# A change to a kernel

A Trainium2 kernel in Tile for eight cores. Each change is traced through the code before it is run; then its result is given, and at the end why.

## The inputs

From the reference program:

~~~python
kernel_name = 'mk_flamingo_gated_d1_seqx_r4_59e8da'
~~~

The reference program's inputs, by name, type and shape, before any split over the cores:

~~~text
x: bfloat16 [4, 512, 512]
fside_BxS2xS2_0: bfloat16 [4, 512, 512]
ctx_1024: bfloat16 [4, 512, 256]
g_xattn: bfloat16 [1]
g_ffn: bfloat16 [1]
L0_ffn_gate_w: bfloat16 [16, 512]
L0_ffn_w_gate: bfloat16 [16, 512, 352]
L0_ffn_w_up: bfloat16 [16, 512, 352]
L0_ffn_w_down: bfloat16 [16, 352, 512]
L0_ffn_ws_gate: bfloat16 [512, 704]
L0_ffn_ws_up: bfloat16 [512, 704]
L0_ffn_ws_down: bfloat16 [704, 512]
~~~

## The kernel

This version passes the check below. Parts that the changes do not touch are left out, as marked.

~~~python
import concourse.bass as bass
from concourse import mybir
from concourse.libnrt import ArmIdentity, get_dma_mask_from_physical
F32 = mybir.dt.float32
BF = mybir.dt.bfloat16
F16 = mybir.dt.float16
I32 = mybir.dt.int32
U32 = mybir.dt.uint32
ALU = mybir.AluOpType
AF = mybir.ActivationFunctionType
AX = mybir.AxisListType
E = mybir.EngineType
GROUPS = [list(range(8))]
CORES = ("core_a", "core_b", "hbm")
PAIRS = ("core_a", "core_b")
EPS = 1e-6
LN_EPS = 1e-5
MAGIC = 1536.0
BIG = 2048.0
ROWS = 2304
MCH = [(0, 128), (128, 128), (256, 96)]
SCH = [(0, 128), (128, 128), (256, 128), (384, 128), (512, 128), (640, 64)]
def input_shard_spec():
    return {
        "x": (PAIRS, "hbm", None),
        "fside_BxS2xS2_0": (PAIRS, None, None),
        "ctx_1024": (PAIRS, None, None),
        "L0_ffn_w_gate": (CORES, None, None),
        "L0_ffn_w_up": (CORES, None, None),
        "L0_ffn_w_down": (CORES, None, None),
    }
def kernel(tc, ins, outs):
    nc = tc.nc
    V, S, G, T = nc.vector, nc.scalar, nc.gpsimd, nc.tensor
    x_in, w_in, dw_in = ins["x"], ins["fside_BxS2xS2_0"], ins["ctx_1024"]
    out = outs[0]
    phys = {ArmIdentity(k, n=128).logical: k for k in range(128)}
    def after(ins_, *events):
        for e in events:
            tc.add_manual_dep(
                ins_.ins, e.ins.name,
                mybir.DependencyInfo(mybir.DependencyClass.Sync, mybir.DependencyReason.DATA),
                reason="load order",
            )
        return ins_
    with (
        tc.sbuf_pool(name="const", bufs=1) as cp,
        tc.sbuf_pool(name="wts", bufs=1) as wp,
        tc.sbuf_pool(name="work", bufs=1) as sp,
        tc.sbuf_pool(name="rot", bufs=2) as rp,
        tc.psum_pool(name="ps", bufs=7) as pp,
        tc.psum_pool(name="fin", bufs=1) as fp,
        tc.manual_schedule(engines={E.PE, E.Activation, E.DVE, E.Pool, E.SP}),
    ):
        def st(shape, dt=F32, name=None, pool=None, **k):
            return (pool or sp).tile(shape, dt, name=name, **k)
        def ps(shape, dt=F32):
            return pp.tile(shape, dt, name="ps", tag="ps")
        def fl(t):
            return t[:].rearrange("p a b -> p (a b)")
        pid = nc.partition_id()
        x_sb = st([128, 2, 512], BF, "x_sb", wp)
        for j in range(2):
            nc.sync.dma_start(out=x_sb[:, j], in_=x_in[0, j * 128:(j + 1) * 128])
        w_sb = st([128, 4, 512], BF, "w_sb", wp)
        for c in range(2):
            nc.sync.dma_start(out=w_sb[:, 2 * c:2 * c + 2], in_=w_in[0, 256 * c:256 * c + 256].rearrange("(c p) d -> p c d", p=128))
        dw_sb = st([128, 4, 256], BF, "dw_sb", wp)
        nc.sync.dma_start(out=dw_sb[:], in_=dw_in[0].rearrange("(c p) i -> p c i", p=128))
        gw_sb = st([16, 512], BF, "gw_sb", wp)
        nc.sync.dma_start(out=gw_sb[:], in_=ins["L0_ffn_gate_w"][:, :])
        gx_sb = st([128, 2], BF, "gx_sb", wp)
        nc.sync.dma_start(out=gx_sb[:, 0:1], in_=ins["g_xattn"][:].rearrange("(o k) -> o k", o=1).broadcast_to([128, 1]))
        nc.sync.dma_start(out=gx_sb[:, 1:2], in_=ins["g_ffn"][:].rearrange("(o k) -> o k", o=1).broadcast_to([128, 1]))
        xg = nc.dram_tensor("xg", [2560, 528], BF)
        yp = nc.dram_tensor("yp", [ROWS, 512], BF)
        e255d = nc.dram_tensor("e255d", [16, 512], BF)
        amx_all = st([128, 8, 8], F32, "amx_all")
        ama_all = st([128, 8, 4], F32, "ama_all")
        m_all = st([128, 8, 32], F16, "m_all")
        parts = [st([128, 8, 256], BF, f"parts{q}") for q in range(4)]
        fin_all = [st([128, 8, 256], BF, f"fin_all{q}") for q in range(4)]
        zero = st([128, 1056], BF, "zero", cp)
        V.memset(zero[:, 0:512], 0.0)
        lneps = st([128, 1], F32, "lneps", cp)
        V.memset(lneps[:], LN_EPS)
        warm = st([128, 1], F32, "warm", cp)
        def table(f):
            S.activation(warm[:], lneps[:], f)
        table(AF.Sqrt)
        iota_i = st([128, 128], I32, "iota_i", cp)
        G.iota(iota_i[:], pattern=[[1, 128]], base=0, channel_multiplier=0)
        col_i = st([128, 1], I32, "col_i", cp)
        G.iota(col_i[:], pattern=[[0, 1]], base=0, channel_multiplier=1)
        iota_f = st([128, 128], F32, "iota_f", cp)
        V.tensor_copy(iota_f[:], iota_i[:])
        col = st([128, 1], F32, "col", cp)
        V.tensor_copy(col[:], col_i[:])
        id32 = st([128, 128], F32, "id32", cp)
        V.tensor_scalar(out=id32[:], in0=iota_f[:], scalar1=col[:], scalar2=None, op0=ALU.is_equal)
        idb = st([128, 128], BF, "idb", cp)
        V.tensor_copy(idb[:], id32[:])
        id16 = st([128, 128], F16, "id16", cp)
        S.copy(id16[:], id32[:])
        hot = fp.tile([128, 512], F32, name="hot")
        def heat(n, cols=512):
            for _ in range(n):
                T.matmul(hot[:, 0:cols], zero[:, 0:128], zero[:, 0:cols], start=True, stop=True)
        heat(6)
        cc_ctx = tc.collective(
            replica_groups=GROUPS, sems=15,
            shared_outs=[amx_all[:], ama_all[:], xg[:, :], m_all[:], e255d[:, :]]
            + [t[:] for t in parts] + [t[:] for t in fin_all],
        )
        with cc_ctx as cc:
            sems = cc.sems
            def send(i, dst, src, **kind):
                return cc.remote_dma_broadcast_einops(dst, src, remote_sem=sems[i], **kind)
            def bcast(i, dst, src, **kind):
                inc = send(i, dst, src, **kind)
                return cc.wait_inc(sems[i], inc, acquire=[dst])
            def stats(src, j, mv):
                b6 = rp.tile([128, 6], F32, name="b6")
                V.bn_stats(out=b6[:], in_=src)
                V.bn_aggr(out=mv[:, j], in_=b6[:])
            def rowbc(colt, n, b=None, lo=0):
                b = b or ps([128, n, 128])
                for c in range(n):
                    T.transpose(b[:, lo + c], colt[:, lo + c:lo + c + 1].broadcast_to([128, 128]), id32[:])
                return b
            utri = st([128, 128], F16, "utri", cp)
            G.tensor_scalar(out=utri[:], in0=iota_f[:], scalar1=col[:], scalar2=None, op0=ALU.is_gt)
            ones = st([128, 128], F16, "ones", cp)
            G.memset(ones[:], 1.0)
            nbig = st([128, 128], F16, "nbig", cp)
            G.tensor_scalar(out=nbig[:], in0=id32[:], scalar1=-BIG, scalar2=None, op0=ALU.mult)
            ut32 = st([32, 32], F16, "ut32", cp)
            G.tensor_copy(ut32[:], utri[0:32, 0:32])
            G.memset(ut32[0:16, 16:32], 0.0)
            vi = st([128, 16], I32, "vi", cp)
            G.iota(vi[:].rearrange("p (r j) -> p r j", j=2), pattern=[[128, 8], [1280, 2]], base=-1024, channel_multiplier=1)
            vc = st([128, 16], F32, "vc", cp)
            G.tensor_copy(vc[:], vi[:])
            di = st([128, 2], I32, "di", cp)
            G.iota(di[:], pattern=[[128, 2]], base=0, channel_multiplier=1)
            dump = st([128, 2], F32, "dump", cp)
            G.tensor_copy(dump[:], di[:])
            prevm = st([128, 64], F16, "prevm", cp)
            G.memset(prevm[:], 0.0)
            for r in range(1, 8):
                G.memset(prevm[:, r * 8:r * 8 + r], 1.0)
            iotaL = st([128, 128, 16], F16, "iotaL", cp)
            def iota_part(i):
                G.tensor_scalar(out=iotaL[:, 32 * i:32 * i + 32], in0=iota_i[:, 32 * i:32 * i + 32].unsqueeze(2).broadcast_to([128, 32, 16]), scalar1=-BIG, scalar2=None, op0=ALU.add)
            iota_part(0)
            iota_part(1)
            mv = st([128, 2, 2], F32, "mv")
            sd = st([128, 2], F32, "sd")
            rs = st([128, 2], F32, "rs")
            xn = st([128, 2, 512], F32, "xn")
            ax = st([128, 2, 512], F32, "ax")
            aw = st([128, 4, 512], BF, "aw")
            amx = st([128, 2, 4], F32, "amx")
            for j in range(2):
# ... lines 165 to 167 left out
            for j in range(2):
                V.reciprocal(rs[:, j:j + 1], sd[:, j:j + 1])
                V.tensor_scalar(out=xn[:, j], in0=x_sb[:, j], scalar1=mv[:, j, 0:1], scalar2=rs[:, j:j + 1], op0=ALU.subtract, op1=ALU.mult)
                p = ps([128, 4, 128])
                for c in range(4):
                    T.transpose(p[:, c], xn[:, j, c * 128:(c + 1) * 128], id32[:])
                pT.append(p)
            heat(4)
            for c in range(2):
                S.activation(aw[:, 2 * c:2 * c + 2], w_sb[:, 2 * c:2 * c + 2], AF.Abs)
            ta = st([128, 2, 512], BF, "ta")
            V.tensor_tensor(out=ta[:, 0], in0=aw[:, 0], in1=aw[:, 1], op=ALU.max)
            V.tensor_reduce(out=amx[:, 0], in_=pT[0][:], axis=AX.X, op=ALU.max, apply_absolute_value=True)
            V.tensor_reduce(out=amx[:, 1], in_=pT[1][:], axis=AX.X, op=ALU.max, apply_absolute_value=True)
            got1 = bcast(0, amx_all[:], fl(amx), repeat="R p f -> S p R f")
            G.memset(zero[:, 512:1056], 0.0)
            iota_part(2)
            for j in range(2):
                S.activation(ax[:, j], xn[:, j], AF.Abs)
            adw = st([128, 4, 256], BF, "adw")
            S.activation(adw[:], dw_sb[:], AF.Abs)
            t1w = st([128, 512], BF, "t1w")
            V.tensor_tensor(out=ta[:, 1], in0=aw[:, 2], in1=aw[:, 3], op=ALU.max)
            V.tensor_tensor(out=t1w[:], in0=ta[:, 0], in1=ta[:, 1], op=ALU.max)
            def colmax_t(t, n):
                p = ps([128, n, 128], BF)
                for c in range(n):
                    T.transpose(p[:, c], t[:, c * 128:(c + 1) * 128], idb[:])
                return p
            def colmax(p, n, name):
                m = st([128, n], F32, name + "m")
                V.tensor_reduce(out=m[:], in_=p[:], axis=AX.X, op=ALU.max)
                m1 = st([128, n], F32, name + "m1")
                V.tensor_scalar(out=m1[:], in0=m[:], scalar1=EPS, scalar2=None, op0=ALU.max)
                r = st([128, n], F32, name + "r")
                V.reciprocal(r[:], m1[:])
                return r
            gwc = st([16, 512], F32, "gwc", cp)
            gsum = st([16, 1], F32, "gsum", cp)
            gmean = st([16, 1], F32, "gmean", cp)
            gwT = st([128, 4, 16], F32, "gwT", cp)
            cp_ = colmax_t(t1w, 4)
            gjunk = st([16, 512], BF, "gjunk", cp)
            S.activation(gjunk[:], gw_sb[:], AF.Copy, accum_out=gsum[:])
            wr = colmax(cp_, 4, "cw")
            heat(6)
            wsg = st([128, 4, 704], BF, "wsg", wp)
            after(nc.sync.dma_start(out=wsg[:], in_=ins["L0_ffn_ws_gate"].rearrange("(c p) i -> p c i", p=128)), got1)
            wsu = st([128, 4, 704], BF, "wsu", wp)
            nc.sync.dma_start(out=wsu[:], in_=ins["L0_ffn_ws_up"].rearrange("(c p) i -> p c i", p=128))
            wg, wu, wd = [], [], []
            for k in range(2):
                a = st([128, 4, 352], BF, f"wg{k}", wp)
                nc.sync.dma_start(out=a[:], in_=ins["L0_ffn_w_gate"][k].rearrange("(c p) i -> p c i", p=128))
                b = st([128, 4, 352], BF, f"wu{k}", wp)
                nc.sync.dma_start(out=b[:], in_=ins["L0_ffn_w_up"][k].rearrange("(c p) i -> p c i", p=128))
                c = st([128, 3, 512], BF, f"wd{k}", wp)
                nc.sync.dma_start(out=c[:, 0:2], in_=ins["L0_ffn_w_down"][k, 0:256].rearrange("(c p) h -> p c h", p=128))
                nc.sync.dma_start(out=c[0:96, 2], in_=ins["L0_ffn_w_down"][k, 256:352])
                wg.append(a); wu.append(b); wd.append(c)
            wsd = st([128, 6, 512], BF, "wsd", wp)
            nc.sync.dma_start(out=wsd[:, 0:5], in_=ins["L0_ffn_ws_down"][0:640].rearrange("(c p) h -> p c h", p=128))
            nc.sync.dma_start(out=wsd[0:64, 5], in_=ins["L0_ffn_ws_down"][640:704])
            def smooth(al, n, wr, name):
                pm = st([128, n], F32, name + "pm")
                V.tensor_reduce(out=pm[:], in_=al[:, bass.ds((pid // 2) * 2, 2)].rearrange("p r (j c) -> p c r j", c=n), axis=AX.XY, op=ALU.max)
                q = st([128, n], F32, name + "q")
                V.scalar_tensor_tensor(out=q[:], in0=pm[:], scalar=EPS, in1=wr[:], op0=ALU.max, op1=ALU.mult)
                s = st([128, n], F32, name + "s")
                S.activation(s[:], q[:], AF.Sqrt)
                s2 = st([128, n], F32, name + "s2")
                V.tensor_scalar(out=s2[:], in0=s[:], scalar1=EPS, scalar2=None, op0=ALU.max)
                r = st([128, n], F32, name + "r")
                V.reciprocal(r[:], s2[:])
                return s2, r
            s1, r1 = smooth(amx_all, 4, wr, "sm1")
            sb = rowbc(s1, 4)
            sb2 = rowbc(s1, 4)
            rb = rowbc(r1, 4)
            heat(6)
            sbS = st([128, 512], F32, "sbS")
            rbS = st([128, 512], F32, "rbS")
            def scales(rm, sc, inv):
                V.tensor_scalar(out=sc, in0=rm, scalar1=EPS, scalar2=1.0 / 127.0, op0=ALU.max, op1=ALU.mult)
                V.reciprocal(inv, sc)
            def rowmax(mag, row, acc, n):
                junk = rp.tile([128, n], BF, name=f"junk{n}")
                V.tensor_tensor_reduce(out=junk[:], in0=mag, in1=row, scale=1.0, scalar=0.0, op0=ALU.mult, op1=ALU.max, accum_out=acc)
            def quant(src, inv, nk, eng=None):
                q = rp.tile([128, nk * 128], F16, name=f"q{nk}{eng is V}")
                if eng is V:
                    V.tensor_scalar(out=q[:], in0=src, scalar1=inv, scalar2=MAGIC, op0=ALU.mult, op1=ALU.add)
                else:
                    S.activation(q[:], src, AF.Copy, scale=inv, bias=MAGIC)
                p = ps([128, nk, 128], F16)
                for k in range(nk):
                    T.transpose(p[:, k], q[:, k * 128:(k + 1) * 128], id16[:])
                return p
            def evac(eng, dst, p):
                if eng is S:
                    S.activation(dst, p[:], AF.Copy, bias=-MAGIC)
                else:
                    V.tensor_scalar(out=dst, in0=p[:], scalar1=-MAGIC, scalar2=None, op0=ALU.add)
            ws = st([128, 4, 512], F32, "ws")
            xs = st([128, 2, 512], F32, "xs")
            wm = st([128, 4], F32, "wm")
            xm = st([128, 2], F32, "xm")
            wsc = st([128, 4], F32, "wsc")
            winv = st([128, 4], F32, "winv")
            xsc = st([128, 2], F32, "xsc")
            xinv = st([128, 2], F32, "xinv")
            wqT = st([128, 4, 512], BF, "wqT")
            xqT = st([128, 4, 256], BF, "xqT")
            wscb_p = None
            V.tensor_tensor(out=ws[:, 0], in0=w_sb[:, 0], in1=fl(sb), op=ALU.mult)
            S.copy(sbS[:], fl(sb2))
            S.copy(rbS[:], fl(rb))
            for c in (3, 2):
                G.tensor_tensor(out=ws[:, c], in0=w_sb[:, c], in1=sbS[:], op=ALU.mult)
            for j in range(2):
                G.tensor_tensor(out=xs[:, j], in0=xn[:, j], in1=rbS[:], op=ALU.mult)
            iota_part(3)
            G.tensor_scalar(out=gmean[:], in0=gsum[:], scalar1=1.0 / 512.0, scalar2=None, op0=ALU.mult)
            G.tensor_scalar(out=gwc[:], in0=gw_sb[:], scalar1=gmean[:], scalar2=None, op0=ALU.subtract)
            def w_mul(c):
                V.tensor_tensor(out=ws[:, c], in0=w_sb[:, c], in1=fl(sb), op=ALU.mult)
            def w_max(c):
                rowmax(aw[:, c], fl(sb), wm[:, c:c + 1], 512)
            def x_max(j):
                rowmax(ax[:, j], fl(rb), xm[:, j:j + 1], 512)
            def sc_(rm, sc):
                V.tensor_scalar(out=sc, in0=rm, scalar1=EPS, scalar2=1.0 / 127.0, op0=ALU.max, op1=ALU.mult)
            w1_ = lambda t, c: t[:, c:c + 1]
            wq = lambda c: wqT[:, :, c * 128:(c + 1) * 128]
            xq = lambda j: xqT[:, :, j * 128:(j + 1) * 128]
            w_max(0); w_mul(1)
            sc_(w1_(wm, 0), w1_(wsc, 0))
            w_max(1)
            V.reciprocal(w1_(winv, 0), w1_(wsc, 0))
            p0 = quant(ws[:, 0], w1_(winv, 0), 4)
            heat(1)
            w_max(3)
            sc_(w1_(wm, 1), w1_(wsc, 1))
            w_max(2)
            V.reciprocal(w1_(winv, 1), w1_(wsc, 1))
            p1 = quant(ws[:, 1], w1_(winv, 1), 4)
            heat(1)
            sc_(wm[:, 2:4], wsc[:, 2:4])
            x_max(0)
            V.reciprocal(winv[:, 2:4], wsc[:, 2:4])
            p3 = quant(ws[:, 3], w1_(winv, 3), 4)
            heat(1)
            evac(V, wq(0), p0)
            sc_(w1_(xm, 0), w1_(xsc, 0))
            p2 = quant(ws[:, 2], w1_(winv, 2), 4)
            heat(1)
            x_max(1)
            V.reciprocal(w1_(xinv, 0), w1_(xsc, 0))
            px0 = quant(xs[:, 0], w1_(xinv, 0), 4)
            heat(1)
            sc_(w1_(xm, 1), w1_(xsc, 1))
            evac(V, wq(1), p1)
            V.reciprocal(w1_(xinv, 1), w1_(xsc, 1))
            px1 = quant(xs[:, 1], w1_(xinv, 1), 4)
            evac(V, wq(3), p3)
            wscb_p = rowbc(wsc, 4)
            evac(S, wq(2), p2)
            table(AF.Silu)
            evac(V, xq(0), px0)
            evac(V, xq(1), px1)
            d2 = st([128, 2, 256], BF, "d2")
            V.tensor_tensor(out=d2[:], in0=adw[:, 0:2], in1=adw[:, 2:4], op=ALU.max)
            d1 = st([128, 256], BF, "d1")
            V.tensor_tensor(out=d1[:], in0=d2[:, 0], in1=d2[:, 1], op=ALU.max)
            wscb = st([128, 512], F32, "wscb")
            S.copy(wscb[:], fl(wscb_p))
            tg = st([128, 2], F32, "tg", cp)
            S.activation(tg[:], gx_sb[:], AF.Tanh)
            a = st([128, 2, 256], F32, "a")
            aa = st([128, 2, 256], F32, "aa")
            ama = st([128, 2, 2], F32, "ama")
            hp = []
            for j in range(2):
                h = ps([128, 512])
                for k in range(4):
                    T.matmul(h[:], xqT[:, k, j * 128:(j + 1) * 128], wqT[:, k], start=(k == 0), stop=(k == 3))
                hp.append(h)
            dcp = colmax_t(d1, 2)
            pg = ps([128, 4, 16])
            for c in range(4):
                T.transpose(pg[:, c], gwc[:, c * 128:(c + 1) * 128], id32[0:16, 0:16])
            heat(2)
            hs = [st([128, 512], F32, f"hs{j}") for j in range(2)]
            sg = [st([128, 256], F32, f"sg{j}") for j in range(2)]
            for j in range(2):
                for half in range(2):
                    cs = slice(256 * half, 256 * half + 256)
                    V.scalar_tensor_tensor(out=hs[j][:, cs], in0=hp[j][:, cs], scalar=xsc[:, j:j + 1], in1=wscb[:, cs], op0=ALU.mult, op1=ALU.mult)
                    if half == 0:
                        S.activation(sg[j][:], hs[j][:, 0:256], AF.Silu)
            pa = []
            for j in range(2):
                V.tensor_tensor(out=a[:, j], in0=sg[j][:], in1=hs[j][:, 256:512], op=ALU.mult)
                p = ps([128, 2, 128])
                for c in range(2):
                    T.transpose(p[:, c], a[:, j, c * 128:(c + 1) * 128], id32[:])
                pa.append(p)
            for j in range(2):
                V.tensor_reduce(out=ama[:, j], in_=pa[j][:], axis=AX.X, op=ALU.max, apply_absolute_value=True)
            got2 = bcast(1, ama_all[:], fl(ama), repeat="R p f -> S p R f")
            table(AF.Sqrt)
            S.copy(gwT[:], pg[:])
            dr = colmax(dcp, 2, "cd")
            heat(6)
            for j in range(2):
                S.activation(aa[:, j], a[:, j], AF.Abs)
            after(nc.sync.dma_start(out=xg[1024:1280].rearrange("(p j) d -> p (j d)", j=2), in_=zero[:]), got2)
            nc.sync.dma_start(out=yp[:, :].rearrange("(q p j) d -> p q (j d)", p=128, j=2), in_=zero[:, 0:1024].unsqueeze(1).broadcast_to([128, 9, 1024]))
            s3, r3 = smooth(ama_all, 2, dr, "sm2")
            sdb = rowbc(s3, 2)
            rdb = rowbc(r3, 2)
            sdb2 = rowbc(s3, 2)
            heat(4)
            sdS = st([128, 256], F32, "sdS")
            rdS = st([128, 256], F32, "rdS")
            ds_ = ws[:, 0:2].rearrange("p a (b c) -> p (a b) c", b=2)
            as_ = st([128, 2, 256], F32, "as_")
            dm = st([128, 4], F32, "dm")
            am = st([128, 2], F32, "am")
            dsc = st([128, 4], F32, "dsc")
            dinv = st([128, 4], F32, "dinv")
# ... lines 399 to 402 left out
            aqT = st([128, 2, 256], BF, "aqT")
            V.tensor_tensor(out=ds_[:, 0:2], in0=dw_sb[:, 0:2], in1=fl(sdb).unsqueeze(1).broadcast_to([128, 2, 256]), op=ALU.mult)
            S.copy(rdS[:], fl(rdb))
            S.copy(sdS[:], fl(sdb2))
            G.tensor_tensor(out=as_[:], in0=a[:], in1=rdS[:].unsqueeze(1).broadcast_to([128, 2, 256]), op=ALU.mult)
            for c in (2, 3):
                G.tensor_tensor(out=ds_[:, c], in0=dw_sb[:, c], in1=sdS[:], op=ALU.mult)
            dq = lambda c: dqT[:, :, c * 128:(c + 1) * 128]
            def d_max(c):
                rowmax(adw[:, c], fl(sdb), w1_(dm, c), 256)
            def a_max(j):
                rowmax(aa[:, j], fl(rdb), w1_(am, j), 256)
            d_max(0)
            d_max(1)
            a_max(0)
            sc_(dm[:, 0:2], dsc[:, 0:2])
            a_max(1)
            V.reciprocal(dinv[:, 0:2], dsc[:, 0:2])
            pd = []
            for c in range(2):
                pd.append(quant(ds_[:, c], w1_(dinv, c), 2))
                heat(1)
            d_max(2)
            V.tensor_scalar(out=dst[:, 0:2], in0=dsc[:, 0:2], scalar1=tg[:, 0:1], scalar2=None, op0=ALU.mult)
            sc_(am[:], asc[:])
            d_max(3)
            V.reciprocal(ainv[:], asc[:])
            sc_(dm[:, 2:4], dsc[:, 2:4])
            evac(V, dq(0), pd[0])
            V.reciprocal(dinv[:, 2:4], dsc[:, 2:4])
            V.tensor_scalar(out=dst[:, 2:4], in0=dsc[:, 2:4], scalar1=tg[:, 0:1], scalar2=None, op0=ALU.mult)
            dscb_p = rowbc(dst, 2)
            pq = [quant(as_[:, j], w1_(ainv, j), 2, V) for j in range(2)]
            evac(V, dq(1), pd[1])
            dscb = st([128, 512], F32, "dscb")
            for c in range(2, 4):
                pd.append(quant(ds_[:, c], w1_(dinv, c), 2))
            dscb_q = ps([128, 2, 128])
            for c in range(2):
                T.transpose(dscb_q[:, c], dst[:, 2 + c:3 + c].broadcast_to([128, 128]), id32[:])
            for j in range(2):
                evac(V, aqT[:, :, j * 128:(j + 1) * 128], pq[j])
            evac(S, dq(2), pd[2])
            evac(V, dq(3), pd[3])
            S.copy(dscb[:, 0:256], fl(dscb_p))
            S.copy(dscb[:, 256:512], fl(dscb_q))
            x1 = st([128, 2, 512], F32, "x1")
            x1T = xs[:].rearrange("p j (c q) -> p j c q", c=4)
            m8 = st([128, 2, 8], F32, "m8")
            i8 = st([128, 2, 8], U32, "i8")
# ... lines 453 to 461 left out
            for j in range(2):
                y = ps([128, 512])
                for k in range(2):
                    T.matmul(y[:], aqT[:, k, j * 128:(j + 1) * 128], dqT[:, k], start=(k == 0), stop=(k == 1))
                yp_.append(y)
            for j in range(2):
                V.scalar_tensor_tensor(out=t1[:, j], in0=yp_[j][:], scalar=asc[:, j:j + 1], in1=dscb[:], op0=ALU.mult, op1=ALU.mult)
            G.tensor_tensor(out=x1[:, 1], in0=t1[:, 1], in1=x_sb[:, 1], op=ALU.add)
            V.tensor_tensor(out=x1[:, 0], in0=t1[:, 0], in1=x_sb[:, 0], op=ALU.add)
            heat(2)
            lg = ps([128, 2, 16])
            hiT = st([128, 4, 256], BF, "hiT")
            o12 = st([128, 2, 2, 16], F32, "o12")
# ... lines 475 to 477 left out
            def gather_x(j):
                return send(3, xg[1280 * j:1280 * j + 1024, 0:512].rearrange("(r p) d -> r p d", r=8), xb[:, j], repeat="R p f -> S R p f", local_sem=sems[14])
            px = []
            for j in range(2):
                p = ps([128, 4, 128])
                for c in range(4):
                    T.transpose(p[:, c], x1[:, j, c * 128:(c + 1) * 128], id32[:])
                px.append(p)
                heat(1)
            S.copy(x1T[:, 0, 0:2], px[0][:, 0:2])
            stats(x1[:, 0], 0, mv2)
            S.activation(sd2[:, 0:1], mv2[:, 0, 1:2], AF.Sqrt, bias=lneps[:])
            S.copy(x1T[:, 0, 2:4], px[0][:, 2:4])
            V.reciprocal(rs2[:, 0:1], sd2[:, 0:1])
            V.tensor_scalar(out=xb[:, 0], in0=x1[:, 0], scalar1=mv2[:, 0, 0:1], scalar2=rs2[:, 0:1], op0=ALU.subtract, op1=ALU.mult)
            inc = gather_x(0)
            stats(x1[:, 1], 1, mv2)
            S.copy(x1T[:, 1], px[1][:])
            S.activation(sd2[:, 1:2], mv2[:, 1, 1:2], AF.Sqrt, bias=lneps[:])
            V.reciprocal(rs2[:, 1:2], sd2[:, 1:2])
            table(AF.Exp)
            V.tensor_scalar(out=nrs[:], in0=rs2[:], scalar1=-1.0, scalar2=None, op0=ALU.mult)
            V.tensor_tensor(out=nm2[:], in0=mv2[:, :, 0], in1=nrs[:], op=ALU.mult)
            S.activation(xb[:, 1], x1[:, 1], AF.Identity, bias=nm2[:, 1:2], scale=rs2[:, 1:2])
            for j in range(2):
                for c in range(4):
                    T.matmul(lg[:, j], x1T[:, j, c], gwT[:, c], start=(c == 0), stop=(c == 3))
            heat(2)
            for j in range(2):
# ... lines 507 to 521 left out
            for j in range(2):
                ex = rp.tile([128, 16], F32, name="ex")
# ... lines 524 to 531 left out
            def up_mm(wt, xT, o, n):
                p = ps([128, 256])
                for k in range(4):
                    T.matmul(p[0:n], wt[:, k, o:o + n], xT[:, k], start=(k == 0), stop=(k == 3))
                return p
            def up_act(dst, pgt, put, n):
                gs = rp.tile([128, 256], F32, name="gs")
                S.activation(gs[0:n], pgt[0:n], AF.Silu)
                V.tensor_tensor(out=dst, in0=gs[0:n], in1=put[0:n], op=ALU.mult)
            def up_piece(wt_g, wt_u, xT, dst, o, n):
                up_act(dst, up_mm(wt_g, xT, o, n), up_mm(wt_u, xT, o, n), n)
            def shared(m):
                o, n = SCH[m]
                up_piece(wsg, wsu, hiT, aS[0:n, m], o, n)
# ... lines 546 to 570 left out
            R = st([128, 2, 16, 2], F16, "R")
            G.tensor_tensor(out=R[:, :, :, 1], in0=vc[:].unsqueeze(1).broadcast_to([128, 2, 16]), in1=ge[:], op=ALU.mult)
            G.tensor_tensor(out=R[:, :, :, 0], in0=vc[:].unsqueeze(1).broadcast_to([128, 2, 16]), in1=R[:, :, :, 1], op=ALU.subtract)
            L = st([128, 2, 128, 16], F16, "L")
# ... lines 575 to 577 left out
            xe = st([128, 2, 2, 528], BF, "xe")
            cc.wait_inc(sems[3], inc, acquire=[xg[:, :]])
            pi = [ps([128, 32, 2]) for k in range(2)]
            def slots(k, i):
                V.tensor_tensor(out=L[:, k, :, i:i + 8], in0=iotaL[:, :, i:i + 8], in1=lo[:, k, i:i + 8].unsqueeze(1).broadcast_to([128, 128, 8]), op=ALU.is_equal)
            def gather(k):
                for i in range(16):
                    T.matmul(pi[k][:], L[:, k, :, i], R[:, k, i].unsqueeze(1).broadcast_to([128, 32, 2]), start=(i == 0), stop=(i == 15))
                V.tensor_scalar(out=idx[:, k], in0=pi[k][:, 0], scalar1=1024.0, scalar2=None, op0=ALU.add)
                for hh in range(2):
                    G.indirect_dma_start(out=xe[:, k, hh], out_offset=None, in_=xg[:, :],
                                         in_offset=bass.IndirectOffsetOnAxis(ap=idx[:, k, hh:hh + 1], axis=0))
# ... lines 590 to 604 left out
            def turn(k, hh, eng):
                p = ps([128, 4, 128], BF)
                for c in range(4):
                    T.transpose(p[:, c], xe[:, k, hh, c * 128:(c + 1) * 128], idb[:])
                if eng is S:
                    S.copy(xeT[:, k, :, hh * 128:(hh + 1) * 128], p[:])
                else:
                    V.tensor_copy(xeT[:, k, :, hh * 128:(hh + 1) * 128], p[:])
            def slot_w(k):
                V.tensor_copy(wsl[:, k], xe[:, k, :, bass.ds(pid * 2 + 512 + k, 1)].bitcast(F16))
            def gate_up(k, m):
                o, n = MCH[m]
                up_piece(wg[k], wu[k], xeT[:, k], aE[0:n, k, m], o, n)
            def down_e(k, hh):
                p = ps([128, 512])
                for m, (o, n) in enumerate(MCH):
                    T.matmul(p[:], aE[0:n, k, m, hh * 128:(hh + 1) * 128], wd[k][0:n, m], start=(m == 0), stop=(m == 2))
                if hh:
                    S.activation(eo[:, k, 1], p[:], AF.Copy, scale=wsl[:, k, 1:2])
                else:
                    V.tensor_scalar(out=eo[:, k, 0], in0=p[:], scalar1=wsl[:, k, 0:1], scalar2=None, op0=ALU.mult)
                return p
            def scatter(k):
                prev = None
                for hh in (1, 0):
                    sc = G.indirect_dma_start(out=yp[:, :], out_offset=bass.IndirectOffsetOnAxis(ap=row[:, k, hh:hh + 1], axis=0),
                                              in_=eo[:, k, hh], in_offset=None, **({"compute_op": ALU.add} if k == 1 else {}))
                    if prev is not None:
                        tc.declare_no_dep(sc.ins, prev.ins, reason="rows of one expert are distinct")
                    prev = sc
            def half_mm(p, wt, o, n, hh):
                t = slice(hh * 128, hh * 128 + 128)
                for k in range(4):
                    T.matmul(p[0:n, t], wt[:, k, o:o + n], xeT[:, 0, k, t], start=(k == 0), stop=(k == 3))
# ... lines 639 to 694 left out
            def exchange(q):
                j, h = quarters[q]
                return send(6 + q, parts[q][:], yp[1280 * j:1280 * j + 1024, 256 * h:256 * h + 256], rearrange="R (S p) f -> S p R f", local_sem=sems[14])
            inc6 = [exchange(q) for q in range(3)] + [None]
            cc.wait_inc(sems[5], inc5, acquire=[e255d[:, :]])
            e255s = st([16, 512], BF, "e255s")
            nc.sync.dma_start(out=e255s[:], in_=e255d[:, :])
            fin = [ps([128, 256]) for q in range(4)]
            def down(q):
                j, h = quarters[q]
                cs = slice(256 * h, 256 * h + 256)
                for m, (o, n) in enumerate(SCH):
                    T.matmul(fin[q][:], aS[0:n, m, j * 128:(j + 1) * 128], wsd[0:n, m, cs], start=(m == 0), stop=False)
            def late(q):
                j, h = quarters[q]
                T.matmul(fin[q][:], wvT[:, j], e255s[:, 256 * h:256 * h + 256], start=False, stop=False)
# ... lines 711 to 719 left out
            def combine(q):
                j, h = quarters[q]
                cc.wait_inc(sems[6 + q], inc6[q], acquire=[parts[q][:]])
                for r in range(8):
                    T.matmul(fin[q][:], idb[:], parts[q][:, r], start=False, stop=(r == 7))
                V.scalar_tensor_tensor(out=fin_all[q][:, 0], in0=fin[q][:], scalar=tg[:, 1:2], in1=x1[:, j, 256 * h:256 * h + 256], op0=ALU.mult, op1=ALU.add)
            def deliver(qs, then=None):
                for arm in tc.SwitchCoreId([E.Pool, E.SP], n=128):
# ... lines 728 to 732 left out
                    for q in qs:
# ... lines 734 to 737 left out
                        else:
                            tot = sum(bin(get_dma_mask_from_physical(ArmIdentity(phys[base + i], n=128).pa.phys, arm.pa.phys)).count("1") for i in range(1, 8))
                            cc.wait_inc(sems[10 + q], tot, acquire=[fin_all[q][:]])
                            nc.sync.dma_start(out=out[:].rearrange("b (r j p) d -> j p (b r) d", r=2, j=2)[j, :, :, 256 * h:256 * h + 256], in_=fin_all[q][:])
                    if then is not None and me:
# ... lines 743 to 750 left out
            deliver([1, 2, 3])
            cc.wait_inc(sems[14], 6 * G.remote_dma_broadcast_local_sem_inc, acquire_for_writing=[yp[:, :], xb[:]], block_collective=True)
~~~

## The check

Each version is built for the chip and then run in the instruction-level simulator with its race detector on. The run must end, and the outputs must be finite and agree with the reference within bounds. A version can fail by a data race, a semaphore race, a deadlock, NaN or inf, wrong values, a read of memory that it has not written, or a refusal by the build. The simulator fills memory that was never written with NaN and refuses most reads of bytes that still belong to an earlier tile. Tile gives a tile its slot at its first write; tiles of one tag take their slots in the order in which the code first writes them, while other ready work may be reordered; a deadlock over slots is found when the kernel is built.

## Change 1, to the kernel above

~~~diff
--- before.py
+++ after.py
@@ -59,6 +59,7 @@
         def fl(t):
             return t[:].rearrange("p a b -> p (a b)")
         pid = nc.partition_id()
+        par = pid % 2
         x_sb = st([128, 2, 512], BF, "x_sb", wp)
         for j in range(2):
             nc.sync.dma_start(out=x_sb[:, j], in_=x_in[0, j * 128:(j + 1) * 128])
@@ -66,7 +67,9 @@
         for c in range(2):
             nc.sync.dma_start(out=w_sb[:, 2 * c:2 * c + 2], in_=w_in[0, 256 * c:256 * c + 256].rearrange("(c p) d -> p c d", p=128))
         dw_sb = st([128, 4, 256], BF, "dw_sb", wp)
-        nc.sync.dma_start(out=dw_sb[:], in_=dw_in[0].rearrange("(c p) i -> p c i", p=128))
+        for o in range(2):
+            at = par * 128 if o == 0 else ((pid + 1) % 2) * 128
+            nc.sync.dma_start(out=dw_sb[:, :, o * 128:o * 128 + 128], in_=dw_in[0].rearrange("(c p) i -> p c i", p=128)[:, :, bass.ds(at, 128)])
         gw_sb = st([16, 512], BF, "gw_sb", wp)
         nc.sync.dma_start(out=gw_sb[:], in_=ins["L0_ffn_gate_w"][:, :])
         gx_sb = st([128, 2], BF, "gx_sb", wp)
@@ -76,7 +79,8 @@
         yp = nc.dram_tensor("yp", [ROWS, 512], BF)
         e255d = nc.dram_tensor("e255d", [16, 512], BF)
         amx_all = st([128, 8, 8], F32, "amx_all")
-        ama_all = st([128, 8, 4], F32, "ama_all")
+        ama_all = st([128, 8, 3], F32, "ama_all")
+        wq = st([128, 2, 1028], BF, "wq")
         m_all = st([128, 8, 32], F16, "m_all")
         parts = [st([128, 8, 256], BF, f"parts{q}") for q in range(4)]
         fin_all = [st([128, 8, 256], BF, f"fin_all{q}") for q in range(4)]
@@ -109,7 +113,7 @@
         heat(6)
         cc_ctx = tc.collective(
             replica_groups=GROUPS, sems=15,
-            shared_outs=[amx_all[:], ama_all[:], xg[:, :], m_all[:], e255d[:, :]]
+            shared_outs=[amx_all[:], ama_all[:], wq[:], xg[:, :], m_all[:], e255d[:, :]]
             + [t[:] for t in parts] + [t[:] for t in fin_all],
         )
         with cc_ctx as cc:
@@ -212,26 +216,28 @@
             wr = colmax(cp_, 4, "cw")
             heat(6)
             wsg = st([128, 4, 704], BF, "wsg", wp)
-            after(nc.sync.dma_start(out=wsg[:], in_=ins["L0_ffn_ws_gate"].rearrange("(c p) i -> p c i", p=128)), got1)
+            nc.sync.dma_start(out=wsg[:], in_=ins["L0_ffn_ws_gate"].rearrange("(c p) i -> p c i", p=128))
             wsu = st([128, 4, 704], BF, "wsu", wp)
-            nc.sync.dma_start(out=wsu[:], in_=ins["L0_ffn_ws_up"].rearrange("(c p) i -> p c i", p=128))
+            after(nc.sync.dma_start(out=wsu[:], in_=ins["L0_ffn_ws_up"].rearrange("(c p) i -> p c i", p=128)), got1)
             wg, wu, wd = [], [], []
-            for k in range(2):
+            def load_expert(k, got=None):
                 a = st([128, 4, 352], BF, f"wg{k}", wp)
-                nc.sync.dma_start(out=a[:], in_=ins["L0_ffn_w_gate"][k].rearrange("(c p) i -> p c i", p=128))
+                ld = nc.sync.dma_start(out=a[:], in_=ins["L0_ffn_w_gate"][k].rearrange("(c p) i -> p c i", p=128))
+                if got is not None:
+                    after(ld, got)
                 b = st([128, 4, 352], BF, f"wu{k}", wp)
                 nc.sync.dma_start(out=b[:], in_=ins["L0_ffn_w_up"][k].rearrange("(c p) i -> p c i", p=128))
                 c = st([128, 3, 512], BF, f"wd{k}", wp)
                 nc.sync.dma_start(out=c[:, 0:2], in_=ins["L0_ffn_w_down"][k, 0:256].rearrange("(c p) h -> p c h", p=128))
                 nc.sync.dma_start(out=c[0:96, 2], in_=ins["L0_ffn_w_down"][k, 256:352])
                 wg.append(a); wu.append(b); wd.append(c)
-            wsd = st([128, 6, 512], BF, "wsd", wp)
-            nc.sync.dma_start(out=wsd[:, 0:5], in_=ins["L0_ffn_ws_down"][0:640].rearrange("(c p) h -> p c h", p=128))
-            nc.sync.dma_start(out=wsd[0:64, 5], in_=ins["L0_ffn_ws_down"][640:704])
-            def smooth(al, n, wr, name):
+            load_expert(0)
+            def smooth(mx, own_mx, n, wr, name):
                 pm = st([128, n], F32, name + "pm")
-                V.tensor_reduce(out=pm[:], in_=al[:, bass.ds((pid // 2) * 2, 2)].rearrange("p r (j c) -> p c r j", c=n), axis=AX.XY, op=ALU.max)
+                V.tensor_reduce(out=pm[:], in_=mx, axis=AX.XY, op=ALU.max)
                 q = st([128, n], F32, name + "q")
+                if own_mx is not None:
+                    V.tensor_tensor(out=pm[:], in0=pm[:], in1=own_mx, op=ALU.max)
                 V.scalar_tensor_tensor(out=q[:], in0=pm[:], scalar=EPS, in1=wr[:], op0=ALU.max, op1=ALU.mult)
                 s = st([128, n], F32, name + "s")
                 S.activation(s[:], q[:], AF.Sqrt)
@@ -240,7 +246,7 @@
                 r = st([128, n], F32, name + "r")
                 V.reciprocal(r[:], s2[:])
                 return s2, r
-            s1, r1 = smooth(amx_all, 4, wr, "sm1")
+            s1, r1 = smooth(amx_all[:, bass.ds((pid // 2) * 2, 2)].rearrange("p r (j c) -> p c r j", c=4), None, 4, wr, "sm1")
             sb = rowbc(s1, 4)
             sb2 = rowbc(s1, 4)
             rb = rowbc(r1, 4)
@@ -268,122 +274,121 @@
                     S.activation(dst, p[:], AF.Copy, bias=-MAGIC)
                 else:
                     V.tensor_scalar(out=dst, in0=p[:], scalar1=-MAGIC, scalar2=None, op0=ALU.add)
-            ws = st([128, 4, 512], F32, "ws")
+            ws = st([128, 2, 512], F32, "ws")
             xs = st([128, 2, 512], F32, "xs")
-            wm = st([128, 4], F32, "wm")
+            wm = st([128, 2], F32, "wm")
             xm = st([128, 2], F32, "xm")
-            wsc = st([128, 4], F32, "wsc")
-            winv = st([128, 4], F32, "winv")
+            winv = st([128, 2], F32, "winv")
             xsc = st([128, 2], F32, "xsc")
             xinv = st([128, 2], F32, "xinv")
-            wqT = st([128, 4, 512], BF, "wqT")
             xqT = st([128, 4, 256], BF, "xqT")
-            wscb_p = None
-            V.tensor_tensor(out=ws[:, 0], in0=w_sb[:, 0], in1=fl(sb), op=ALU.mult)
+            scales_of = lambda o: wq[:, o, 1024:1028].bitcast(F32)
+            ints_of = lambda o: wq[:, o, 0:1024].rearrange("p (k e) -> p k e", k=4)
+            wsc = scales_of(0)
+            w1_ = lambda t, c: t[:, c:c + 1]
+            wqs = lambda i: ints_of(0)[:, :, i * 128:(i + 1) * 128]
+            xq = lambda j: xqT[:, :, j * 128:(j + 1) * 128]
+            def mine(t, i):
+                return t[:, bass.ds(par + 2 * i, 1)].rearrange("p o d -> p (o d)")
+            def w_max(i):
+                rowmax(mine(aw, i), fl(sb), w1_(wm, i), 512)
+            def x_max(j):
+                rowmax(ax[:, j], fl(rb), w1_(xm, j), 512)
+            def sc_(rm, sc):
+                V.tensor_scalar(out=sc, in0=rm, scalar1=EPS, scalar2=1.0 / 127.0, op0=ALU.max, op1=ALU.mult)
             S.copy(sbS[:], fl(sb2))
             S.copy(rbS[:], fl(rb))
-            for c in (3, 2):
-                G.tensor_tensor(out=ws[:, c], in0=w_sb[:, c], in1=sbS[:], op=ALU.mult)
-            for j in range(2):
-                G.tensor_tensor(out=xs[:, j], in0=xn[:, j], in1=rbS[:], op=ALU.mult)
-            iota_part(3)
-            G.tensor_scalar(out=gmean[:], in0=gsum[:], scalar1=1.0 / 512.0, scalar2=None, op0=ALU.mult)
-            G.tensor_scalar(out=gwc[:], in0=gw_sb[:], scalar1=gmean[:], scalar2=None, op0=ALU.subtract)
-            def w_mul(c):
-                V.tensor_tensor(out=ws[:, c], in0=w_sb[:, c], in1=fl(sb), op=ALU.mult)
-            def w_max(c):
-                rowmax(aw[:, c], fl(sb), wm[:, c:c + 1], 512)
-            def x_max(j):
-                rowmax(ax[:, j], fl(rb), xm[:, j:j + 1], 512)
-            def sc_(rm, sc):
-                V.tensor_scalar(out=sc, in0=rm, scalar1=EPS, scalar2=1.0 / 127.0, op0=ALU.max, op1=ALU.mult)
-            w1_ = lambda t, c: t[:, c:c + 1]
-            wq = lambda c: wqT[:, :, c * 128:(c + 1) * 128]
-            xq = lambda j: xqT[:, :, j * 128:(j + 1) * 128]
-            w_max(0); w_mul(1)
+            G.tensor_tensor(out=ws[:, 1], in0=mine(w_sb, 1), in1=sbS[:], op=ALU.mult)
+            G.tensor_tensor(out=xs[:, 0], in0=xn[:, 0], in1=rbS[:], op=ALU.mult)
+            w_max(0)
+            V.tensor_tensor(out=ws[:, 0], in0=mine(w_sb, 0), in1=fl(sb), op=ALU.mult)
             sc_(w1_(wm, 0), w1_(wsc, 0))
             w_max(1)
             V.reciprocal(w1_(winv, 0), w1_(wsc, 0))
+            sc_(w1_(wm, 1), w1_(wsc, 1))
+            x_max(0)
+            V.reciprocal(w1_(winv, 1), w1_(wsc, 1))
+            sc_(w1_(xm, 0), w1_(xsc, 0))
             p0 = quant(ws[:, 0], w1_(winv, 0), 4)
             heat(1)
-            w_max(3)
-            sc_(w1_(wm, 1), w1_(wsc, 1))
-            w_max(2)
-            V.reciprocal(w1_(winv, 1), w1_(wsc, 1))
             p1 = quant(ws[:, 1], w1_(winv, 1), 4)
-            heat(1)
-            sc_(wm[:, 2:4], wsc[:, 2:4])
-            x_max(0)
-            V.reciprocal(winv[:, 2:4], wsc[:, 2:4])
-            p3 = quant(ws[:, 3], w1_(winv, 3), 4)
-            heat(1)
-            evac(V, wq(0), p0)
-            sc_(w1_(xm, 0), w1_(xsc, 0))
-            p2 = quant(ws[:, 2], w1_(winv, 2), 4)
-            heat(1)
+            wscb_p = rowbc(wsc, 2)
+            evac(V, wqs(0), p0)
+            V.reciprocal(w1_(xinv, 0), w1_(xsc, 0))
             x_max(1)
-            V.reciprocal(w1_(xinv, 0), w1_(xsc, 0))
+            evac(V, wqs(1), p1)
+            for arm in tc.SwitchCoreId([E.Pool], n=128):
+                me = arm.logical % 8
+                to = ArmIdentity(phys[arm.logical - me + (me ^ 1)], n=128).pa
+                mask = get_dma_mask_from_physical(arm.pa.phys, to.phys)
+                back = get_dma_mask_from_physical(to.phys, arm.pa.phys)
+                cc.remote_dma(wq[:, 1], wq[:, 0], remote_sem=sems[4], pid=to.pnc, routing_id=to.rid, dma_engine_mask=mask)
+                gotp = cc.wait_inc(sems[4], bin(back).count("1"), acquire=[wq[:, 1]])
+            sc_(w1_(xm, 1), w1_(xsc, 1))
+            V.tensor_tensor(out=xs[:, 1], in0=xn[:, 1], in1=rbS[:], op=ALU.mult)
+            V.reciprocal(w1_(xinv, 1), w1_(xsc, 1))
+            wscb = st([128, 2, 256], F32, "wscb")
+            S.copy(wscb[:, 0], fl(wscb_p))
             px0 = quant(xs[:, 0], w1_(xinv, 0), 4)
             heat(1)
-            sc_(w1_(xm, 1), w1_(xsc, 1))
-            evac(V, wq(1), p1)
-            V.reciprocal(w1_(xinv, 1), w1_(xsc, 1))
             px1 = quant(xs[:, 1], w1_(xinv, 1), 4)
-            evac(V, wq(3), p3)
-            wscb_p = rowbc(wsc, 4)
-            evac(S, wq(2), p2)
             table(AF.Silu)
+            tg = st([128, 2], F32, "tg", cp)
+            S.activation(tg[:], gx_sb[:], AF.Tanh)
             evac(V, xq(0), px0)
             evac(V, xq(1), px1)
             d2 = st([128, 2, 256], BF, "d2")
             V.tensor_tensor(out=d2[:], in0=adw[:, 0:2], in1=adw[:, 2:4], op=ALU.max)
             d1 = st([128, 256], BF, "d1")
             V.tensor_tensor(out=d1[:], in0=d2[:, 0], in1=d2[:, 1], op=ALU.max)
-            wscb = st([128, 512], F32, "wscb")
-            S.copy(wscb[:], fl(wscb_p))
-            tg = st([128, 2], F32, "tg", cp)
-            S.activation(tg[:], gx_sb[:], AF.Tanh)
+            iota_part(3)
+            G.tensor_scalar(out=gmean[:], in0=gsum[:], scalar1=1.0 / 512.0, scalar2=None, op0=ALU.mult)
+            G.tensor_scalar(out=gwc[:], in0=gw_sb[:], scalar1=gmean[:], scalar2=None, op0=ALU.subtract)
             a = st([128, 2, 256], F32, "a")
             aa = st([128, 2, 256], F32, "aa")
-            ama = st([128, 2, 2], F32, "ama")
-            hp = []
-            for j in range(2):
-                h = ps([128, 512])
-                for k in range(4):
-                    T.matmul(h[:], xqT[:, k, j * 128:(j + 1) * 128], wqT[:, k], start=(k == 0), stop=(k == 3))
-                hp.append(h)
+            ama = st([128, 3], F32, "ama")
+            hs = st([128, 2, 2, 256], F32, "hs")
+            sg = st([128, 2, 128], F32, "sg")
+            def hidden(o):
+                h = ps([128, 2, 256])
+                for j in range(2):
+                    for k in range(4):
+                        T.matmul(h[:, j], xqT[:, k, j * 128:(j + 1) * 128], ints_of(o)[:, k], start=(k == 0), stop=(k == 3))
+                for j in range(2):
+                    V.scalar_tensor_tensor(out=hs[:, o, j], in0=h[:, j], scalar=xsc[:, j:j + 1], in1=wscb[:, o], op0=ALU.mult, op1=ALU.mult)
+                    S.activation(sg[:, j], hs[:, o, j, 0:128], AF.Silu)
+                p = ps([128, 2, 128])
+                for j in range(2):
+                    V.tensor_tensor(out=a[:, j, o * 128:(o + 1) * 128], in0=sg[:, j], in1=hs[:, o, j, 128:256], op=ALU.mult)
+                    T.transpose(p[:, j], a[:, j, o * 128:(o + 1) * 128], id32[:])
+                V.tensor_reduce(out=ama[:, o:o + 1], in_=fl(p), axis=AX.X, op=ALU.max, apply_absolute_value=True)
+            hidden(0)
+            V.tensor_copy(ama[:, 2:3], ama[:, 0:1])
             dcp = colmax_t(d1, 2)
             pg = ps([128, 4, 16])
             for c in range(4):
                 T.transpose(pg[:, c], gwc[:, c * 128:(c + 1) * 128], id32[0:16, 0:16])
             heat(2)
-            hs = [st([128, 512], F32, f"hs{j}") for j in range(2)]
-            sg = [st([128, 256], F32, f"sg{j}") for j in range(2)]
-            for j in range(2):
-                for half in range(2):
-                    cs = slice(256 * half, 256 * half + 256)
-                    V.scalar_tensor_tensor(out=hs[j][:, cs], in0=hp[j][:, cs], scalar=xsc[:, j:j + 1], in1=wscb[:, cs], op0=ALU.mult, op1=ALU.mult)
-                    if half == 0:
-                        S.activation(sg[j][:], hs[j][:, 0:256], AF.Silu)
-            pa = []
-            for j in range(2):
-                V.tensor_tensor(out=a[:, j], in0=sg[j][:], in1=hs[j][:, 256:512], op=ALU.mult)
-                p = ps([128, 2, 128])
-                for c in range(2):
-                    T.transpose(p[:, c], a[:, j, c * 128:(c + 1) * 128], id32[:])
-                pa.append(p)
-            for j in range(2):
-                V.tensor_reduce(out=ama[:, j], in_=pa[j][:], axis=AX.X, op=ALU.max, apply_absolute_value=True)
-            got2 = bcast(1, ama_all[:], fl(ama), repeat="R p f -> S p R f")
+            S.copy(gwT[:], pg[:])
+            wscb_o = ps([128, 2, 128])
+            for c in range(2):
+                T.transpose(wscb_o[:, c], scales_of(1)[:, c:c + 1].broadcast_to([128, 128]), id32[:])
+            S.copy(wscb[:, 1], fl(wscb_o))
+            hidden(1)
+            got2 = bcast(1, ama_all[:], ama[:], repeat="R p f -> S p R f")
             table(AF.Sqrt)
-            S.copy(gwT[:], pg[:])
             dr = colmax(dcp, 2, "cd")
             heat(6)
             for j in range(2):
                 S.activation(aa[:, j], a[:, j], AF.Abs)
+            load_expert(1, gotp)
             after(nc.sync.dma_start(out=xg[1024:1280].rearrange("(p j) d -> p (j d)", j=2), in_=zero[:]), got2)
+            wsd = st([128, 6, 512], BF, "wsd", wp)
+            nc.sync.dma_start(out=wsd[:, 0:5], in_=ins["L0_ffn_ws_down"][0:640].rearrange("(c p) h -> p c h", p=128))
+            nc.sync.dma_start(out=wsd[0:64, 5], in_=ins["L0_ffn_ws_down"][640:704])
             nc.sync.dma_start(out=yp[:, :].rearrange("(q p j) d -> p q (j d)", p=128, j=2), in_=zero[:, 0:1024].unsqueeze(1).broadcast_to([128, 9, 1024]))
-            s3, r3 = smooth(ama_all, 2, dr, "sm2")
+            pair = (pid // 2) * 2 + (pid + 1) % 2
+            s3, r3 = smooth(ama_all[:, bass.ds(pair, 1), 1:3].rearrange("p (o r) c -> p c o r", o=1), ama[:, 0:2], 2, dr, "sm2")
             sdb = rowbc(s3, 2)
             rdb = rowbc(r3, 2)
             sdb2 = rowbc(s3, 2)
~~~

### Trace

1. The hunks, in order.
 - `par = pid % 2` is new. `dw_sb` is loaded in two column halves, own half first.
 - `ama_all` becomes [128, 8, 3]. A new tile `wq` [128, 2, 1028] BF joins `shared_outs`.
 - The load order moves: `wsu` instead of `wsg` waits on `got1`, `load_expert(1, gotp)` comes late, and `wsd` comes later.
 - `smooth` takes an AP and an optional own maximum.
 - `ws`, `wm`, `wsc` and `winv` shrink to two chunks. `wqT` and the lambda `wq` go.
 - A `SwitchCoreId` block sends `wq[:, 0]` to the partner's `wq[:, 1]` on `sems[4]`.
 - `hidden(o)` replaces the matmul, silu and max stage. `wscb`, `hs`, `sg` and `ama` change shape. One xs multiply moves from G to V, and `iota_part(3)` and `gwc` move later.

2. Split of the weight. `x` is sharded over PAIRS and "hbm", while the weights are sharded over PAIRS only, and the old `smooth` reduces rows `(pid // 2) * 2` and the next. So cores 2m and 2m+1 hold the same `w` and `dw` and different tokens. `mine(t, i)` takes chunk `par + 2 * i`: an even core takes 0 and 2, an odd core 1 and 3. Chunks 0 and 1 are gate and 2 and 3 are up, as `hs[..., 0:256]` went through Silu before. Each core thus quantizes one gate chunk and its matching up chunk. `s1` comes from the pair maximum and the full `wr`, so it is equal on both cores, and the partner's integers and scales fit.

3. Is every byte of `wq[:, 0]` written before it is sent? `ints_of(0)` is 4 by 256; `wqs(0)` fills e 0..127 and `wqs(1)` e 128..255 for each k. Elements 1024..1027, seen as two F32, are filled by the two `sc_` calls. That is all 1028. The F32 views start at bytes 2048 and 2056 + 2048 = 4104 of the tile, both multiples of 4, which meets the element-size rule on the Trainium skill's page "SBUF — State Buffer". All five writes are on V and precede the block in code, so the tracked read by the send waits for them.

4. Exchange on `sems[4]`. The sender uses `mask` from arm to partner. The receiver waits for `bin(back).count("1")`, with `back` from partner to arm. `deliver` counts the same way: popcount of the mask from source to arm. For me = 0 the partner is 1, and for me = 7 it is 6. One sender per receiver, one wait, total popcount(back). Does another increment reach `sems[4]`? The printed lines use 0, 1, 3, 5, 6 to 9, 10 to 13 and 14; lines with the `m_all` send are left out, so its number is not visible. No printed line collides.

5. Can the partner write `wq[:, 1]` too early? Nothing local touches those bytes before the acquire, and `wq` is declared in `shared_outs` before the collective opens. Local writes go to bytes 0..2055 and remote ones to 2056..4111 of each partition, so they do not overlap. `wq[:, 0]` is never rewritten, so the missing `local_sem` leaves no write racing with the send's read.

6. Could the Pool wait close a cycle? Each Pool queue holds its send before its wait. The send needs p0 and p1 evacuated, which needs PE, S, V and Pool work that stands earlier and waits only on `got1`. After the wait come `iota_part(3)` and `gwc`; PE's `pg` transposes wait for `gwc`, then S copies `gwT`. None of these stands ahead of either core's send. No cycle.

7. `gotp` is rebound in every arm and ends as the wait of the last one. `load_expert(1, gotp)` puts an edge from an SP load to an instruction inside an arm. The weight loaded does not depend on the exchange, so if the edge binds only loosely no data is affected. Readers of `wq[:, 1]` get their own edges from `acquire=[wq[:, 1]]`, present in each arm. How the builder joins a manual edge out of an arm is not shown; it stays as residual risk.

8. PSUM slots, seven of tag ps: pT0, pT1, cp_, sb, sb2, rb, p0 fill seven. p1, wscb_p and px0 take the slots of pT0, pT1 and cp_, all read earlier. px1 takes that of sb2, released by the S copy placed before `w_max(0)`. h of `hidden(0)` takes sb's, whose last reads are `w_max(1)` and the ws[:, 0] multiply. Its p takes a slot of p0, p1 or rb, whose last readers stand earlier. Then come dcp, pg, wscb_o, h, p; of the old ones only dcp stays live, until `colmax(dcp, 2, "cd")`. At no point is a releasing reader behind the tile that needs the slot.

9. `h` [128, 2, 256] F32 is 2048 bytes, one bank, with two groups. Does the j = 1 `start` harm j = 0? By the Trainium skill's page "PSUM — Partial Sum Buffer" a first matmul clears bits over the bank, not data, and the hazard is for groups open at once. Here j = 0 has its k = 3 before j = 1 starts, and nothing adds to it later. V reads both halves intact.

10. `hidden(0)`: columns 0..127 of `h` are own gate, 128..255 own up; `wscb[:, 0]` has the same order from `rowbc(wsc, 2)`. `a[:, j, 0:128]` is own channels and `a[:, j, 128:256]` the partner's. `hidden(1)` uses `wscb[:, 1]`, written from `scales_of(1)` after the acquire. `sg` is overwritten in trip 1 after its trip 0 readers, a tracked dependence.

11. Second smoothing. `ama` holds own, other, own copy; all three columns are written before the broadcast. For core 2, `pair` = 2 + 1 = 3; for core 7, 6 + 0 = 6. Columns 1:3 of the partner's row are its other half (this core's own channels), then its own half (this core's other). That is the order of `ama[:, 0:2]`. The AP becomes [128, 2, 1, 1], reduced over XY to [128, 2], then joined by max with the own values. All tokens of the pair enter.

12. Does the channel permutation reach the down product consistently? `dw_sb` columns 0..127 come from `par * 128`, the rest from `((pid + 1) % 2) * 128`: offsets 0 and 128, within 256. `dr`, `s3`, `ds_`, `as_`, `dqT` and `aqT` all follow own, other. Row maxima and the sum over k do not depend on that order beyond rounding.

13. Leftovers. `ds_ = ws[:, 0:2]` still fits the two-chunk `ws`. `xs` keeps its shape for `x1T`. `dqT` is defined in left-out lines, unchanged by the diff. Space falls: `wqT` (4096 bytes) and half of `ws` (4096) go, `wq` adds 4112, `sg` shrinks. `wg[1]` and `wsd` load before their readers in code, under the same names. The V multiply for `xs[:, 1]` and the G operand `mine(w_sb, 1)` are SBUF only, legal for both engines.

14. Weighing. No certain fault stands. The riskiest new access is the partner's write into `wq[:, 1]` read by PE; it is closed by `cc.wait_inc(sems[4], bin(back).count("1"), acquire=[wq[:, 1]])`. What remains open is the manual edge to an in-arm wait and the unseen semaphore number of `m_all`. The forecast is a pass.

Verdict before the run: it passes the check (chance of passing: 73 in 100).

### Result

The version produced NaN or inf.

~~~text
concourse.bass_interp.WorkerFailure: Worker process crashed during simulation: 1 (exit code 1), 4 (exit code 1), 6 (exit code 1), 8 (exit code 1)
Worker 1 raised bass_rust.NonfiniteError: wq_137 has 1 nan elements, 0.0007599708171206226%
(The other workers' errors are in this exception's `raised`, and on stderr.)
~~~

## Trying a fix

The message counts 1 NaN in `wq`; 1 over 0.00000760 is 131584 = 128 * 1028, one whole half of the tile read as BF. Only `cc.remote_dma(wq[:, 1], wq[:, 0], ...)` reads such a half. Elements 0..1023 are integers, but 1024..1027 hold two F32 scales, put there through `scales_of`. Read as BF, the low 16 bits of a scale are arbitrary mantissa bits, and where they read as exponent all ones with a nonzero rest they are a NaN. With 256 scales per core about one such pattern is expected, so some workers fail and others do not. The change set it off by declaring `wq` BF. The exchange must carry a type finite for both parts: as F32, an integer pair takes its exponent from the odd BF integer, at most 127 in size. Declaring the tile F32 keeps the send, the acquire and the shared output of one type.

~~~diff
--- before.py
+++ after.py
@@ -81,5 +81,5 @@
         amx_all = st([128, 8, 8], F32, "amx_all")
         ama_all = st([128, 8, 3], F32, "ama_all")
-        wq = st([128, 2, 1028], BF, "wq")
+        wq = st([128, 2, 514], F32, "wq")
         m_all = st([128, 8, 32], F16, "m_all")
         parts = [st([128, 8, 256], BF, f"parts{q}") for q in range(4)]
@@ -283,6 +283,6 @@
             xinv = st([128, 2], F32, "xinv")
             xqT = st([128, 4, 256], BF, "xqT")
-            scales_of = lambda o: wq[:, o, 1024:1028].bitcast(F32)
-            ints_of = lambda o: wq[:, o, 0:1024].rearrange("p (k e) -> p k e", k=4)
+            scales_of = lambda o: wq[:, o, 512:514]
+            ints_of = lambda o: wq[:, o, 0:512].bitcast(BF).rearrange("p (k e) -> p k e", k=4)
             wsc = scales_of(0)
             w1_ = lambda t, c: t[:, c:c + 1]
~~~

The send now reads 514 finite F32 values per partition, and the matmuls read only the integers through the BF view. The bytes, 2056 per half, and their places stay as they were, so space, the exchange and its count are unchanged. The new risk is the widening view from F32 to BF, whose 512 elements must become 1024. Faults later than the exchange may have been hidden, the second hidden half and the late loads first of all. A pass is likely. Chance of passing: 82 in 100.

The patched version passed the check.

The run confirms that storing `wq` as F32 is enough for the check; the two hunks need each other, so neither was tested alone. The patch only quiets the check: bytes, order and values stay as before, and nothing was run on a chip. It gives up no overlap and no part of the change. The F16 view in `slot_w` needs no mending: an F16 reads as a BF NaN only where it is itself NaN.

## Why change 1 failed

The deciding rule is drawn from the message's element count: finiteness was judged on BF elements, the dtype in which the send read the bytes. Before the change no printed line kept F32 bits in a BF tile. The send had BF on both sides, and the Trainium skill's page "DMA: Bandwidth & Descriptors" ties a cast to differing dtypes. On a chip the same bytes would be copied unchanged; only the checker objects.

The trace in hindsight. Step 3 went wrong. It met the F32 views, counted the elements and tested alignment, then closed. It assumed that written bytes are clean bytes, and never asked what `wq[:, 0]` shows when the send reads it as BF. The printed code was enough to see the bit patterns, though not that the checker would judge them. With near-random low bits and 8 cores each sending 256 such half-words, a hit on some core was nearly certain. Step 14 repeats the miss by ranking order alone.

Step 6 is also false in its mechanism: `gotp = cc.wait_inc(...)` executes nothing on Pool by default, so that call itself puts no wait ahead of `iota_part(3)` and `gwc`. Its finding of no cycle survives. The doubt over `gotp` in steps 7 and 14 did not matter: the patched version keeps those lines. The byte sums in steps 3, 5 and 13 recount correctly. Step 3's "All five writes are on V" does not: two `evac` calls and two `sc_` calls make four writes to `wq[:, 0]`, though all four are on V and stand before the send.

To carry over. When a change packs values of one dtype by bitcast into a tile that is then read in another, as float32 scales moved as bf16 here, check what bit patterns they form in the reading dtype, since this simulator judged finiteness in the dtype of that access.
